# A change to a kernel

A Trainium2 kernel in raw Bass. Each change is traced through the code before it is run; then its result is given, and at the end why.

## The inputs

From the reference program:

~~~python
kernel_name = 'mk_cond_seq_d4_seqx_r4_98c09a'
~~~

The reference program's inputs, by name, type and shape:

~~~text
x: float32 [2, 1024, 256]
cond_1024: float32 [2, 256]
L0_cond_attention_weights: float32 [256, 16]
L0_cond_temperature: float32 [1, 1, 16]
L0_cond_values: float32 [256, 16, 64]
L0_cond_operator: float32 [1024, 256]
L0_cond_ff1: float32 [512, 256]
L0_cond_ff1_bias: float32 [1, 1, 256]
L0_cond_ff2: float32 [256, 256]
L0_cond_ff2_bias: float32 [1, 1, 256]
L0_cond_ln_gamma: float32 [256]
L0_cond_ln_beta: float32 [256]
L1_cond_norm1_w: float32 [256]
L1_cond_film1_w: float32 [256, 512]
L1_cond_film1_b: float32 [512]
L1_cond_q_w: float32 [256, 256]
L1_cond_q_b: float32 [256]
L1_cond_k_w: float32 [256, 256]
L1_cond_k_b: float32 [256]
L1_cond_v_w: float32 [256, 256]
L1_cond_v_b: float32 [256]
L1_cond_proj_w: float32 [256, 256]
L1_cond_proj_b: float32 [256]
L1_cond_norm2_w: float32 [256]
L1_cond_film2_w: float32 [256, 512]
L1_cond_film2_b: float32 [512]
L1_cond_mlp_w1: float32 [256, 1024]
L1_cond_mlp_b1: float32 [1024]
L1_cond_mlp_w2: float32 [1024, 256]
L1_cond_mlp_b2: float32 [256]
L2_cond_ln_g: float32 [256]
L2_cond_ln_b: float32 [256]
L2_cond_Wg: float32 [256, 256]
L2_cond_bg: float32 [256]
L2_cond_Wb: float32 [256, 256]
L2_cond_bb: float32 [256]
L2_cond_Wqkv: float32 [768, 256]
L2_cond_bqkv: float32 [768]
L2_cond_Wp: float32 [256, 256]
L2_cond_bp: float32 [256]
L2_cond_W1: float32 [1024, 256]
L2_cond_b1: float32 [1024]
L2_cond_W2: float32 [256, 1024]
L2_cond_b2: float32 [256]
L3_cond_W_ada: float32 [256, 256]
L3_cond_b_ada: float32 [256]
L3_cond_ln1_g: float32 [256]
L3_cond_ln1_b: float32 [256]
L3_cond_Wqkv: float32 [3072, 256]
L3_cond_qn_g: float32 [64]
L3_cond_qn_b: float32 [64]
L3_cond_kn_g: float32 [64]
L3_cond_kn_b: float32 [64]
L3_cond_Wout: float32 [256, 1024]
L3_cond_mlp_g: float32 [256]
L3_cond_mlp_b: float32 [256]
L3_cond_Wgate: float32 [8, 256]
L3_cond_fc1s: float32 [8, 1024, 256]
L3_cond_b1s: float32 [8, 1024]
L3_cond_fc2s: float32 [8, 256, 1024]
L3_cond_b2s: float32 [8, 256]
~~~

## The kernel

This version passes the check below. Parts that the changes do not touch are left out, as marked.

~~~python
from contextlib import ExitStack
import concourse.bass as bass
from concourse import mybir
F32 = mybir.dt.float32
F32R = mybir.dt.float32r
U32 = mybir.dt.uint32
I32 = mybir.dt.int32
ALU = mybir.AluOpType
ACT = mybir.ActivationFunctionType
AX = mybir.AxisListType
P = 128
B, S, D = 2, 1024, 256
T = B * S // P
TB = S // P
KF = D // P
C = 512
NC = B * S // C
TC = C // P
H = 16
class Semaphores:
    def __init__(self, nc):
        self.nc, self.held = nc, []
    def sem(self, name):
        self.held.append(self.nc.alloc_semaphore(name=name))
        return self.held[-1]
# ... lines 26 to 31 left out
class Stage:
    def __init__(self, nc, sems, name):
        self.nc, self.sems, self.name, self.ctx = nc, sems, name, ExitStack()
# ... lines 35 to 39 left out
    def sb(self, name, shape, dt=F32):
        return self.ctx.enter_context(self.nc.sbuf_tensor(f"{self.name}_{name}", shape, dt))
    def ps(self, name, shape=(P, C), dt=F32):
        return self.ctx.enter_context(self.nc.psum_tensor(f"{self.name}_{name}", list(shape), dt))
    def sem(self, name):
        return self.sems.sem(f"{self.name}_{name}")
    def block(self):
        return self.ctx.enter_context(self.nc.Block())
def load_and_turn(nc, sems, g, x):
    with Stage(nc, sems, "load") as s:
        banks = [s.ps(f"turned{i}") for i in range(8)]
        loaded = [s.sem(f"loaded{c}") for c in range(NC)]
        made, turned, copied = s.sem("made"), s.sem("turned"), s.sem("copied")
        X, xT, ident = g["X"], g["xT"], g["ident"]
# ... lines 54 to 81 left out
def layer0(nc, sems, g, w):
    EPS_ATT, EPS_LN = 1e-30, 1e-6
    FT = H * 64 // P
    with Stage(nc, sems, "l0") as s:
        X, xT = g["X"], g["xT"]
# ... lines 87 to 106 left out
        oT = s.sb("oT", [P, KF, C])
# ... lines 108 to 118 left out
        def _(sp):
            sp.dma_start(aw[:, :, :], w["aw"].rearrange("(k p) h -> p k h", p=P)).then_inc(awl, 16)
            sp.dma_start(temp[:, :], w["temp"].rearrange("a b h -> h (a b)"), allow_slow_non_contiguous=True).then_inc(awl, 16)
            loads = [(val, w["val"].rearrange("(k p) h d -> p k (h d)", p=P)),
# ... lines 123 to 182 left out
        def _(pe):
# ... lines 184 to 192 left out
            for c in range(NC):
# ... lines 194 to 215 left out
                for m in range(KF):
                    for k in range(2 * KF):
                        src = xT[:, k, cc] if k < KF else oT[:, k - KF, :]
# ... lines 219 to 228 left out
        def _(dve):
# ... lines 230 to 249 left out
            def rows(c):
                cc = slice(c * C, (c + 1) * C)
                at = c * C % S
# ... lines 253 to 288 left out
class NormTurn:
    def __init__(self, s, X, gain, shift, ident, banks, eps, mean=True, bufs=2, name="norm"):
        self.X, self.gain, self.shift, self.ident, self.banks = X, gain, shift, ident, banks
        self.eps, self.mean, self.bufs = eps, mean, bufs
        self.st, self.mv = s.sb(f"{name}_st", [P, T, 6]), s.sb(f"{name}_mv", [P, T, 2])
        self.rstd, self.sq = s.sb(f"{name}_rstd", [P, T]), s.sb(f"{name}_sq", [P, T])
        self.xn = s.sb(f"{name}_xn", [P, 2 * TC, D])
        self.out = s.sb(f"{name}_out", [P, bufs, KF, C])
        self.chain, self.inverse, self.root = s.sem(f"{name}_chain"), s.sem(f"{name}_inverse"), s.sem(f"{name}_root")
        self.normed, self.turned, self.ready = s.sem(f"{name}_normed"), s.sem(f"{name}_turned"), s.sem(f"{name}_ready")
        self.steps = 0
# ... lines 300 to 349 left out
def rows(ap):
# ... lines 351 to 361 left out
        one = s.sb("one", [P, 2, KF, B])
        bank = [s.ps(f"bank{i}") for i in range(2)]
        loaded, summed, ch = s.sem("loaded"), s.sem("summed"), s.sem("chain")
# ... lines 365 to 399 left out
                    step(dve.tensor_copy(g["shift"][:, i, k, :], raw[:, i, KF + k, :]))
def layer1_qkv(nc, sems, g, w):
    with Stage(nc, sems, "l1qkv") as s:
# ... lines 403 to 409 left out
        loaded, scaled, qks, qkc, vs, vc = (s.sem(n) for n in ("loaded", "bias_scaled", "qk_sum", "qk_copied",
# ... lines 411 to 478 left out
def layer1_attention(nc, sems, g, w):
    G = T // TC
    with Stage(nc, sems, "l1att") as s:
        X, qT, kT, v, ident = g["X"], g["qT"], g["kT"], g["v"], g["ident"]
# ... lines 483 to 485 left out
        pT = s.sb("pT", [P, 2, TB, C])
        oT = s.sb("oT", [P, KF, C])
        nmax, total, inv = (s.sb(n, [P, T]) for n in ("nmax", "total", "inv"))
        score = [s.ps(f"score{i}", (P, S)) for i in range(2)]
        ring = [s.ps(f"ring{i}") for i in range(2)]
        ob = [s.ps(f"out{i}") for i in range(KF)]
        (loaded, xbs, scores, maxes, exps, filled, emptied, outs, outc, inverse) = (s.sem(n) for n in (
            "loaded", "bias_added", "scores", "maxes", "exps", "ring_filled", "ring_emptied", "out_sum",
            "out_copied", "inverse"))
# ... lines 495 to 505 left out
        def _(pe):
            use = [0]
            def turn(t):
                pe.wait_ge(exps, t + 1)
                for half in range(2):
                    if use[0] >= 2:
                        pe.wait_ge(emptied, use[0] - 1)
                    for i in range(TC):
                        mm = pe.transpose(ring[use[0] % 2][:, i * P:(i + 1) * P],
                                          prob[:, t % 2, (half * TC + i) * P:(half * TC + i + 1) * P], ident[:, :])
                    mm.then_inc(filled, 1)
                    use[0] += 1
# ... lines 518 to 607 left out
def layer1_mlp(nc, sems, g, w):
    F = 4 * D // P
    with Stage(nc, sems, "l1mlp") as s:
        X = g["X"]
# ... lines 612 to 617 left out
        loaded, xbs, ups, upc, downs, downc = (s.sem(n) for n in ("loaded", "bias_added", "up_sum", "up_copied",
                                                                  "down_sum", "down_added"))
# ... lines 620 to 688 left out
class Turn:
    def __init__(self, s, jobs, ident, banks, name="turn"):
        self.jobs, self.ident, self.banks = jobs, ident, banks
        self.nat = [s.sb(f"{name}_nat{i}", [P, src.shape[0] // P, src.shape[1]]) for i, (src, _) in enumerate(jobs)]
        self.loaded = [s.sem(f"{name}_loaded{i}") for i in range(len(jobs))]
        self.turned, self.copied = s.sem(f"{name}_turned"), s.sem(f"{name}_copied")
        self.quads = [(i, q) for i, (src, _) in enumerate(jobs) for q in range(src.shape[0] * src.shape[1] // P // C)]
    def sp_load(self, sp):
        for i, (src, _) in enumerate(self.jobs):
# ... lines 698 to 716 left out
class Heads:
    LAG = 2
    def __init__(self, s, parts, V, out, ident, hd, vscale, seqs=1):
        self.s, self.parts, self.V, self.out, self.ident = s, parts, V, out, ident
        self.hd, self.vscale = hd, vscale
        self.reps = 2 if hd == 64 else 4
        self.passes = 2 if hd == 64 else 1
        self.cols = P // (64 if hd == 64 else 32)
        self.mw = P // self.cols
        self.K = s.sb("K", [P, 2, S], F32R)
        self.Q = s.sb("Q", [P, 2, self.passes, S], F32R)
        self.vs = s.sb("vs", [P, 2, TB, self.mw])
        self.prob = s.sb("prob", [P, 4, S])
        self.pT = s.sb("pT", [P, 2, TB, S])
        self.osb = s.sb("osb", [P, 2, S // self.cols])
        self.nmax, self.total, self.inv = (s.sb(n, [P, 4]) for n in ("nmax", "total", "inv"))
        self.score = [s.ps(f"score{i}", (P, S)) for i in range(2)]
        self.ring = [s.ps(f"ring{i}") for i in range(2)]
        self.ob = s.ps("out", (P, C))
        self.zeroed, self.seen = s.sem("zeroed"), s.sem("seen")
        self.loaded = [s.sem(f"loaded{i}") for i in range(2)]
        self.stored = [s.sem(f"stored{i}") for i in range(2)]
        (self.scores, self.maxes, self.exps, self.invs, self.scaled, self.turned, self.emptied_d, self.emptied_a,
         self.staged, self.outs, self.ocopied) = (s.sem(n) for n in (
             "scores", "maxes", "exps", "inverses", "scaled", "turned", "emptied_by_dve", "emptied_by_act",
             "v_staged", "out_sum", "out_copied"))
        kh, kl, qh, ql = parts
        if hd == 64:
            self.loads = [(self.K, None, 0, kh), (self.K, None, 64, kl), (self.Q, 0, 0, qh), (self.Q, 0, 64, qh),
                          (self.Q, 1, 0, ql), (self.Q, 1, 64, ql)]
        else:
            self.loads = [(self.K, None, 0, kh), (self.K, None, 16, kl), (self.K, None, 32, kh), (self.K, None, 48, kl),
                          (self.Q, 0, 0, qh), (self.Q, 0, 16, qh), (self.Q, 0, 32, ql), (self.Q, 0, 48, ql)]
    N = B * H
    @staticmethod
    def need(eng, sem, value):
        if not isinstance(value, int) or value > 0:
            eng.wait_ge(sem, value)
    def run(self, eng, head):
        head(0, 0, 0)
        head(1, 1, 0)
        with eng.Fori(1, self.N // 2) as i:
            head(2 * i, 0, i)
            head(2 * i + 1, 1, i)
        head(self.N, 0, self.N // 2)
    def sp_program(self, sp):
        def load(n, u, i):
            self.need(sp, self.scores, TB * (n - 1))
            for dst, ps, row, src in self.loads:
                d = dst[row:row + self.hd, u, :] if ps is None else dst[row:row + self.hd, u, ps, :]
                sp.dma_start(d.bitcast(F32), src[bass.ds(n, 1), :, :].rearrange("a d s -> (a d) s")).then_inc(self.loaded[u], 16)
        def store(n, u):
            for c in range(self.cols):
                w = S // self.cols
                sp.dma_start(self.out[bass.ds(n, 1), :, c * w:(c + 1) * w].rearrange("a d s -> (a d) s"),
                             self.osb[c * self.mw:c * self.mw + self.hd, u, :]).then_inc(self.stored[u], 16)
        if self.hd != 64:
            sp.wait_ge(self.zeroed, 3)
        for u in range(2):
            sp.sem_inc(self.stored[u], 16 * self.cols)
        load(0, 0, 0)
        def head(n, u, i):
            if not isinstance(n, int) or n + 1 < self.N:
                if isinstance(n, int):
                    load(n + 1, 1 - u, 0)
                else:
                    load(n + 1, 1 - u, i)
            if not isinstance(n, int) or n >= 2:
                self.need(sp, self.ocopied, n - 1)
                store(n - 2, u)
        head(0, 0, 0)
        head(1, 1, 0)
        with sp.Fori(1, self.N // 2 - 1) as i:
            head(2 * i, 0, i)
            head(2 * i + 1, 1, i)
        head(self.N - 2, 0, self.N // 2 - 1)
        head(self.N - 1, 1, self.N // 2 - 1)
        head(self.N, 0, self.N // 2)
        sp.wait_ge(self.ocopied, self.N)
        store(self.N - 1, 1)
        for u in range(2):
            sp.wait_ge(self.stored[u], 16 * self.cols * (self.N // 2 + 1))
    def pe_program(self, pe):
        mixes = {2: [0], 3: [1], 4: [2, 3], 5: [4], 6: [5, 6], 7: [7]}
        def head(n, u, i):
            end = isinstance(n, int) and n == self.N
            for t in range(TB):
                g = TB * n + t
                if not end:
                    if t == 0:
                        pe.wait_ge(self.loaded[u], (i + 1) * 16 * len(self.loads))
# ... lines 808 to 813 left out
                    mm.then_inc(self.scores, 1)
                before = not isinstance(n, int) or n >= 1
                if before or t >= self.LAG:
                    if not end or t < self.LAG:
                        pe.wait_ge(self.scaled, g - self.LAG + 1)
                        for half, emptied in enumerate((self.emptied_d, self.emptied_a)):
                            self.need(pe, emptied, g - self.LAG)
                            for k in range(TC):
                                kk = half * TC + k
                                mm = pe.transpose(self.ring[half][:, k * P:(k + 1) * P],
                                                  self.prob[:, (t - self.LAG) % 4, kk * P:(kk + 1) * P], self.ident[:, :])
                            mm.then_inc(self.turned, 1)
                if before and t in mixes:
                    if t == self.LAG:
                        pe.wait_ge(self.emptied_d, TB * n)
                        pe.wait_ge(self.emptied_a, TB * n)
                        pe.wait_ge(self.staged, n)
# ... lines 831 to 839 left out
    def dve_program(self, dve):
        for u in range(2):
            dve.memset(self.vs[:, u, :, :], 0.0).then_inc(self.zeroed, 1)
        if self.hd != 64:
            dve.memset(self.K[64:P, :, :].bitcast(F32), 0.0)
            dve.memset(self.Q[64:P, :, :, :].bitcast(F32), 0.0).then_inc(self.zeroed, 1)
        def head(n, u, i):
            end = isinstance(n, int) and n == self.N
            before = not isinstance(n, int) or n >= 1
            for t in range(TB):
                g = TB * n + t
                if not end:
                    dve.wait_ge(self.scores, g + 1)
                    self.need(dve, self.exps, g - 3)
                    dve.tensor_reduce(self.nmax[:, t % 4:t % 4 + 1], self.score[t % 2][:, :], AX.X, ALU.max,
                                      negate=True).then_inc(self.maxes, 1)
                if (before or t >= 1) and (not end or t < 1):
                    dve.wait_ge(self.exps, g)
                    self.need(dve, self.scaled, g - 4)
                    q = (t - 1) % 4
                    dve.reciprocal(self.inv[:, q:q + 1], self.total[:, q:q + 1]).then_inc(self.invs, 1)
                if (before or t >= self.LAG) and (not end or t < self.LAG):
                    self.empty(dve, n, u, t, g, 0)
        self.run(dve, head)
    def empty(self, eng, n, u, t, g, half):
        eng.wait_ge(self.turned, 2 * (g - self.LAG) + half + 1)
        mine = t >= self.LAG
        q = (t - self.LAG) % TB
        slot = u if mine else 1 - u
        if mine and t == self.LAG:
            self.need(eng, self.outs, n - 1)
        dst = self.pT[:, slot, half * TC:(half + 1) * TC, q * P:(q + 1) * P]
        src = self.ring[half][:, :].rearrange("p (k q) -> p k q", k=TC)
        if half == 0:
            eng.tensor_copy(dst, src).then_inc(self.emptied_d, 1)
        else:
            eng.activation(dst, src, ACT.Copy).then_inc(self.emptied_a, 1)
    def act_program(self, act):
        def head(n, u, i):
            end = isinstance(n, int) and n == self.N
            before = not isinstance(n, int) or n >= 1
            for t in range(TB):
                g = TB * n + t
                if not end:
                    act.wait_ge(self.maxes, g + 1)
                    self.need(act, self.turned, 2 * (g - 3))
                    q = t % 4
                    act.activation(self.prob[:, q, :], self.score[t % 2][:, :], ACT.Exp, bias=self.nmax[:, q:q + 1],
                                   accum_out=self.total[:, q:q + 1]).then_inc(self.exps, 1)
                if (before or t >= self.LAG) and (not end or t < self.LAG):
                    self.empty(act, n, u, t, g, 1)
                if t == 1 and (not isinstance(n, int) or n >= 2):
                    self.ocopy(act, n - 2, u, i)
            if end:
                self.ocopy(act, self.N - 1, 1, self.N // 2)
        self.run(act, head)
    def ocopy(self, act, n, u, i):
        act.wait_ge(self.outs, n + 1)
        act.wait_ge(self.stored[u], 16 * self.cols * i)
        act.activation(self.osb[:, u, :], self.ob[:, 0:S // self.cols], ACT.Copy).then_inc(self.ocopied, 1)
    def pool_program(self, pool):
        pool.wait_ge(self.zeroed, 2)
        def head(n, u, i):
            if isinstance(n, int) and n == self.N:
                return
            self.need(pool, self.outs, n - 1)
            pool.tensor_copy(self.vs[:, u, :, 0:self.hd],
                             self.V[:, bass.ds(n, 1), :, :].rearrange("p a k d -> p (a k) d")).then_inc(self.staged, 1)
            for t in range(TB):
                q = t % 4
                pool.wait_ge(self.invs, TB * n + t + 1)
                pool.sem_inc(self.seen, 1)
# ... lines 912 to 917 stand in the diff
        wgT, wbT = s.sb("wgT", [P, KF * D]), s.sb("wbT", [P, KF * D])
        bank = [s.ps(f"bank{i}") for i in range(4)]
        colb, rowb = s.ps("colb"), [s.ps(f"rowb{i}") for i in range(B)]
        turn = Turn(s, [(w["Wg"], wgT), (w["Wb"], wbT), (w["Wqkv"], g["w2qkvT"]), (w["Wp"], g["w2pT"])], ident, bank)
        condB = s.sb("condB", [P, KF, B, P])
        lg, lb, bg, bb = (s.sb(n, [P, KF]) for n in ("lg", "lb", "bg", "bb"))
        rlg, rlb, rbg, rbb = (s.sb(n, [P, D]) for n in ("rlg", "rlb", "rbg", "rbb"))
        gm, bt = s.sb("gm", [P, KF, B]), s.sb("bt", [P, KF, B])
        rg, rb_ = s.sb("rg", [P, B, D]), s.sb("rb", [P, B, D])
        loaded, spread, cols, rws, ch = (s.sem(n) for n in ("loaded", "spread", "cols", "rows", "chain"))
        block = s.block()
        @block.sync
        def _(sp):
            turn.sp_load(sp)
            for t_, n in ((lg, "lng"), (lb, "lnb"), (bg, "bg"), (bb, "bb")):
                sp.dma_start(t_[:, :], columns(w[n]), allow_slow_non_contiguous=True).then_inc(loaded, 16)
            for t_, n in ((rlg, "lng"), (rlb, "lnb"), (rbg, "bg"), (rbb, "bb")):
                sp.dma_start(t_[:, :], rows(w[n])).then_inc(loaded, 16)
        @block.tensor
        def _(pe):
            turn.pe_turn(pe)
            turn.wait_all(pe)
            pe.wait_ge(spread, 1)
            for i, wt in enumerate((wgT, wbT)):
# ... lines 942 to 947 left out
            for b in range(B):
                for i, wt in enumerate((wgT, wbT)):
                    for kf in range(KF):
                        mm = pe.matmul(rowb[b][:, i * D:(i + 1) * D], condB[:, kf, b, :], wt[:, kf * D:(kf + 1) * D],
# ... lines 952 to 954 left out
        def _(dve):
# ... lines 956 to 960 left out
            dve.tensor_copy(condB[:, :, :, :].rearrange("p k b m -> p (k b) m"),
                            condT[:, :, :].rearrange("p k b -> p (k b)").unsqueeze(2).broadcast_to([P, KF * B, P])).then_inc(spread, 1)
            turn.dve_copy(dve)
            dve.wait_ge(loaded, 128)
            dve.wait_ge(cols, 1)
            for k in range(KF):
                step(dve.tensor_scalar(gm[:, k, :], colb[:, k * B:(k + 1) * B], bg[:, k:k + 1], None, ALU.add))
                step(dve.tensor_scalar(bt[:, k, :], colb[:, (KF + k) * B:(KF + k + 1) * B], bb[:, k:k + 1], None, ALU.add))
                step(dve.tensor_scalar(g["gain2"][:, k, :], gm[:, k, :], lg[:, k:k + 1], None, ALU.mult))
                step(dve.scalar_tensor_tensor(g["shift2"][:, k, :], gm[:, k, :], lb[:, k:k + 1], bt[:, k, :],
                                              ALU.mult, ALU.add))
            for b in range(B):
                dve.wait_ge(rws, b + 1)
                step(dve.tensor_tensor(rg[:, b, :], rowb[b][:, 0:D], rbg[:, :], ALU.add))
                step(dve.tensor_tensor(rb_[:, b, :], rowb[b][:, D:2 * D], rbb[:, :], ALU.add))
                step(dve.tensor_tensor(g["rgain2"][:, b, :], rg[:, b, :], rlg[:, :], ALU.mult))
                step(dve.tensor_tensor(rg[:, b, :], rg[:, b, :], rlb[:, :], ALU.mult))
                step(dve.tensor_tensor(g["rshift2"][:, b, :], rg[:, b, :], rb_[:, b, :], ALU.add))
def layer2_qkv(nc, sems, g, w):
    HD = D // H
    with Stage(nc, sems, "l2qkv") as s:
        X, V, wT = g["X"], g["V2"], g["w2qkvT"]
# ... lines 983 to 989 left out
        loaded, sums, fulls, his, los, stored, vs, vc = (s.sem(n) for n in (
# ... lines 991 to 993 left out
        def _(sp):
            sp.dma_start(bc[:, :, :], w["bqkv"].rearrange("(m p c) -> p m c", p=P, c=3)).then_inc(loaded, 16)
            sp.dma_start(br[:, :], rows(w["bqkv"])).then_inc(loaded, 16)
            for c in range(NC):
                b, at = c * C // S, c * C % S
                sp.wait_ge(his, (c + 1) * 4)
                sp.wait_ge(los, (c + 1) * 4)
                for n in range(4):
                    qk, m = divmod(n, KF)
                    for part, src in enumerate((hi, lo)):
                        dst = g["parts2"][(1 - qk) * 2 + part]
                        h0 = b * H + m * (P // HD)
                        sp.dma_start(dst[h0:h0 + P // HD, :, at:at + C].rearrange("h d s -> (h d) s"),
                                     src[:, c % 2, n, :].bitcast(F32)).then_inc(stored, 16)
                sp.wait_ge(stored, (c + 1) * 8 * 16)
        @block.scalar
        def _(act):
# ... lines 1011 to 1019 left out
            for c in range(NC):
                nt.act_root(act, c)
                if c >= 2:
                    act.wait_ge(vs, (c - 1) * 2)
# ... lines 1024 to 1028 left out
        def _(pe):
            nt.pe_turn(pe, 0)
            for c in range(NC):
# ... lines 1032 to 1043 left out
                for t in range(TC):
# ... lines 1045 to 1048 left out
                    if t % 2:
                        mm.then_inc(vs, 1)
        @block.vector
        def _(dve):
            dve.wait_ge(loaded, 32)
            bv = br[:, 2:3 * D:3].rearrange("p (h d) -> p h d", h=H)
            def split(c):
                b = c * C // S
                for t in range(TC):
                    dve.wait_ge(vs, c * 2 + t // 2 + 1)
                    dve.tensor_tensor(V[:, b * H:(b + 1) * H, (c * TC + t) % TB, :],
                                      bank[6 + t // 2][:, (t % 2) * D:(t % 2 + 1) * D].rearrange("p (h d) -> p h d", h=H),
                                      bv, ALU.add).then_inc(vc, 1)
                if c >= 2:
                    dve.wait_ge(stored, (c - 1) * 8 * 16)
                for n in range(4):
                    dve.wait_ge(fulls, c * 4 + n + 1)
                    dve.tensor_copy(hi[:, c % 2, n, :], full[:, c % 2, n, :]).then_inc(his, 1)
                    dve.wait_ge(his, c * 4 + n + 1)
                    dve.tensor_tensor(lo[:, c % 2, n, :], full[:, c % 2, n, :], hi[:, c % 2, n, :].bitcast(F32),
                                      ALU.subtract).then_inc(los, 1)
            for c in range(NC):
                nt.dve_stats(dve, c)
                nt.dve_norm(dve, c)
# ... lines 1073 to 1081 stand in the diff
            heads.sp_program(sp)
        @block.tensor
        def _(pe):
            heads.pe_program(pe)
        @block.vector
        def _(dve):
            heads.dve_program(dve)
        @block.scalar
        def _(act):
            heads.act_program(act)
        @block.gpsimd
        def _(pool):
            heads.pool_program(pool)
def project_out(nc, sems, g, name, out, wT, hd, tail, bias=None, eps=None):
    J = H * hd // P
    HJ = P // hd
    with Stage(nc, sems, name) as s:
        X = g["X"]
        oT = s.sb("oT", [P, 2, J, C])
        bank = [s.ps(f"bank{i}") for i in range(4)]
        loaded = [s.sem(f"loaded{i}") for i in range(2)]
        bl, sums, added, xbs = (s.sem(n) for n in ("bias_loaded", "sums", "added", "bias_added"))
        if tail:
# ... lines 1105 to 1110 stand in the diff
        def _(sp):
            if tail:
                sp.dma_start(br[:, :], rows(bias)).then_inc(bl, 16)
            for c in range(NC):
                b, at = c * C // S, c * C % S
                if c >= 2:
# ... lines 1117 to 1127 stand in the diff
                        pe.wait_ge(added, (n - 3) * 2)
                    for j in range(J):
                        mm = pe.matmul(bank[n % 4][:, (t % 2) * D:(t % 2 + 1) * D], oT[:, c % 2, j, t * P:(t + 1) * P],
                                       wT[:, j * D:(j + 1) * D], start=j == 0, stop=j == J - 1)
                    if t % 2:
                        mm.then_inc(sums, 1)
        @block.vector
        def _(dve):
# ... lines 1136 to 1141 stand in the diff
            if tail:
                n = [0]
                def step(ins):
                    n[0] += 1
                    ins.then_inc(ch, 1)
                    dve.wait_ge(ch, n[0])
                dve.wait_ge(added, T)
                for t in range(T):
                    step(dve.bn_stats(st[:, t, :], X[:, t, :]))
                    step(dve.bn_aggr(mv[:, t, :], st[:, t, :]))
                step(dve.tensor_scalar(rstd[:, :], mv[:, :, 1], eps, None, ALU.add))
                dve.reciprocal(rstd[:, :], rstd[:, :]).then_inc(inverse, 1)
                dve.wait_ge(root, 1)
                for t in range(T):
                    b = t // TB
                    step(dve.tensor_scalar(xn[:, t, :], X[:, t, :], mv[:, t, 0:1], rstd[:, t:t + 1],
                                           ALU.subtract, ALU.mult))
                    step(dve.tensor_tensor(xn[:, t, :], xn[:, t, :], g["rgain2"][:, b, :], ALU.mult))
                    dve.tensor_tensor(xn[:, t, :], xn[:, t, :], g["rshift2"][:, b, :], ALU.add).then_inc(normed, 1)
        if tail:
# ... lines 1162 to 1173 left out
def layer3_prepare(nc, sems, g, w):
    HD = 64
    with Stage(nc, sems, "l3p") as s:
        ident, condT = g["ident"], g["condT"]
        waT = s.sb("waT", [P, KF * D])
        bank = [s.ps(f"bank{i}") for i in range(4)]
        colb, gateb = s.ps("colb"), s.ps("gateb")
        turn = Turn(s, [(w["Wada"], waT), (w["Wqkv"], g["w3qkvT"]), (w["Wout"], g["w3oT"])], ident, bank)
# ... lines 1182 to 1185 left out
        loaded, silus, cols, gates, ch = (s.sem(n) for n in ("loaded", "silu", "cols", "gate_turned", "chain"))
        block = s.block()
        @block.sync
        def _(sp):
            turn.sp_load(sp)
# ... lines 1191 to 1193 left out
            for i, n in enumerate(("qng", "qnb", "kng", "knb")):
# ... lines 1195 to 1199 left out
        def _(act):
            act.activation(sc[:, :, :], condT[:, :, :], ACT.Silu).then_inc(silus, 1)
            act.wait_ge(loaded, NL)
            act.activation(g["headln"][:, 0:2], g["headln"][:, 0:2], ACT.Copy, scale=HD ** -0.5).then_inc(silus, 1)
        @block.tensor
        def _(pe):
            turn.pe_turn(pe)
            turn.wait_all(pe)
# ... lines 1208 to 1218 left out
        def _(dve):
# ... lines 1220 to 1225 left out
            turn.wait_all(dve)
# ... lines 1227 to 1238 left out
def layer3_qkv(nc, sems, g, w):
    HD, QK, J = 64, 2 * H * 64, 4
    with Stage(nc, sems, "l3qkv") as s:
        X, V, wT, ident = g["X"], g["V3"], g["w3qkvT"], g["ident"]
# ... lines 1243 to 1250 left out
        (sums, copied, squared, vs, vc, ch, inverse, root, normed, turned, fulls, his, los) = (s.sem(n) for n in (
            "qk_sum", "qk_copied", "squared", "v_sum", "v_copied", "chain", "inverse", "root", "normed", "turned",
            "full", "hi", "lo"))
        stored = [s.sem(f"stored{j}") for j in range(J)]
        block = s.block()
        @block.sync
        def _(sp):
            for tt in range(T):
                b, at = tt // TB, tt % TB * P
                for j in range(J):
                    n = tt * J + j
                    for part, src, made in ((0, hi, his), (1, lo, los)):
                        sp.wait_ge(made, n + 1)
                        dst = g["parts3"][(2 if j < J // 2 else 0) + part]
                        n0 = b * H + (j % 2) * 8
                        sp.dma_start(dst[n0:n0 + 8, :, at:at + P].rearrange("(j a) d s -> (a d) j s", a=2),
                                     src[:, j, :].bitcast(F32).rearrange("p (j s) -> p j s", j=4)).then_inc(stored[j], 16)
            for j in range(J):
                sp.wait_ge(stored[j], T * 32)
        @block.tensor
        def _(pe):
# ... lines 1272 to 1274 left out
            def turn(tt):
                pe.wait_ge(normed, tt + 1)
                for j in range(J):
                    n = tt * J + j
                    if n >= 2:
                        pe.wait_ge(fulls, n - 1)
                    for i in range(4):
                        mm = pe.transpose(bank[n % 2][:, i * P:(i + 1) * P], xn[:, (j * 4 + i) * P:(j * 4 + i + 1) * P],
                                          ident[:, :])
                    mm.then_inc(turned, 1)
            for tt in range(T + 1):
                if tt < T:
                    c, t = divmod(tt, TC)
                    for j in range(J + 2):
                        if tt >= 1:
                            if j < J:
                                pe.wait_ge(squared, (tt - 1) * J + j + 1)
                            else:
                                pe.wait_ge(vc, (tt - 1) * 2 + j - J + 1)
# ... lines 1294 to 1296 left out
                        mm.then_inc(sums if j < J else vs, 1)
# ... lines 1298 to 1300 left out
        def _(act):
# ... lines 1302 to 1304 left out
            for tt in range(T):
# ... lines 1306 to 1308 left out
                for j in range(J):
                    act.wait_ge(sums, tt * J + j + 1)
                    act.activation(qk[:, tt % 2, j * C:(j + 1) * C], bank[2 + j][:, :], ACT.Copy).then_inc(copied, 1)
# ... lines 1312 to 1314 left out
                for i in range(2):
                    act.wait_ge(vs, tt * 2 + i + 1)
                    n0 = b * H + i * 8
# ... lines 1318 to 1367 left out
def layer3_choose(nc, sems, g, out):
    with Stage(nc, sems, "choose") as s:
        X, ident = g["X"], g["ident"]
# ... lines 1371 to 1376 left out
        mx, tot = s.sb("mx", [P, T]), s.sb("tot", [P, T])
        gate = s.sb("gate", [P, E, T])
        same, below, tmp = s.sb("same", [P, P]), s.sb("below", [P, P]), s.sb("tmp", [P, P])
        G, hit, gt, eq, rank, sel, pos = (s.sb(n, [P, P]) for n in ("G", "hit", "gt", "eq", "rank", "sel", "pos"))
        zero = s.sb("zero", [P, P])
        cnt, off, need = s.sb("cnt", [P, 2]), s.sb("off", [P, 4]), s.sb("need", [P, 1])
# ... lines 1383 to 1532 left out
def layer3_experts(nc, sems, g, w, out):
    F = 4 * D // P
    with Stage(nc, sems, "moe") as s:
        ident, idx, cgate = g["ident"], g["idx"], g["cgate"]
# ... lines 1537 to 1544 left out
        wl, bl, gl = ([s.sem(f"{n}{i}") for i in range(2)] for n in ("weights", "biases", "gathered"))
        (wturned, wcopied, tturned, gts, ups, gelus, downs, biased, gated, scattered) = (s.sem(n) for n in (
# ... lines 1547 to 1551 left out
        def _(sp):
            for e in range(E):
# ... lines 1554 to 1562 left out
                sp.dma_start(b2[:, u, :], rows(w["b2"][e, :])).then_inc(bl[u], 16)
        @block.gpsimd
        def _(pool):
            def gather(e):
# ... lines 1567 to 1569 left out
                for h in range(CT):
                    pool.indirect_dma_start(tok[:, u, h, :], None, g["tokn"],
                                            bass.IndirectOffsetOnAxis(ap=idx[:, e, h:h + 1], axis=0)).then_inc(gl[u], 16)
# ... lines 1573 to 1583 left out
        def _(pe):
            def weights(e):
                u = e % 2
                pe.wait_ge(wl[u], 32 * (e // 2 + 1))
                for q in range(QW):
# ... lines 1589 to 1591 left out
                    for j in range(4):
                        if q < 4:
                            c, r = divmod(4 * q + j, F)
                            src = n1[:, u, r, c * P:(c + 1) * P]
                        else:
                            c, r = divmod(4 * (q - 4) + j, KF)
                            src = n2[:, u, r, c * P:(c + 1) * P]
# ... lines 1599 to 1653 left out
        def _(dve):
            def weights(e):
# ... lines 1656 to 1658 left out
                for q in range(QW):
                    n = e * QW + q
                    dst = w1T[:, u, q * C:(q + 1) * C] if q < 4 else w2T[:, u, (q - 4) * C:(q - 3) * C]
                    dve.wait_ge(wturned, n + 1)
                    dve.tensor_copy(dst, wb[n % 3][:, :]).then_inc(wcopied, 1)
            weights(0)
            for e in range(E):
# ... lines 1666 to 1672 left out
                for h in range(CT):
# ... lines 1674 to 1676 left out
                    dve.tensor_scalar(res[:, u, h, :], res[:, u, h, :], cgate[:, e, h:h + 1], None, ALU.mult).then_inc(gated, 1)
# ... lines 1678 to 1688 left out
def build(nc, d, out):
# ... lines 1690 to 1693 left out
    def dram(name, shape):
        return nc.dram_tensor(name, shape, F32).ap()
    with ExitStack() as always:
        def sb(ctx, name, shape, dt=F32):
            g[name] = ctx.enter_context(nc.sbuf_tensor(name, shape, dt))
        g = {}
        sb(always, "X", [P, T, D])
        sb(always, "ident", [P, P])
# ... lines 1702 to 1706 left out
        with Semaphores(nc) as sems, ExitStack() as c:
            sb(c, "gain", [P, 2, KF, B])
            sb(c, "shift", [P, 2, KF, B])
            layer1_film(nc, sems, g, w[1])
            with ExitStack() as c2:
                sb(c2, "qT", [P, KF, B * S])
                sb(c2, "kT", [P, KF, B * S])
                sb(c2, "v", [P, T, D])
                layer1_qkv(nc, sems, g, w[1])
                layer1_attention(nc, sems, g, w[1])
            layer1_mlp(nc, sems, g, w[1])
        with Semaphores(nc) as sems, ExitStack() as c:
            for name, shape in (("w2qkvT", [P, KF * 3 * D]), ("w2pT", [P, KF * D]), ("gain2", [P, KF, B]),
                                ("shift2", [P, KF, B]), ("rgain2", [P, B, D]), ("rshift2", [P, B, D]),
# ... lines 1721 to 1730 stand in the diff
                                ("gain3", [P, KF, B]), ("shift3", [P, KF, B]), ("cgate", [P, E, CT])):
                sb(c, name, shape)
            sb(c, "idx", [P, E, CT], U32)
            g["parts3"] = [dram(n, (B * H, 64, S)) for n in ("l3_k_hi", "l3_k_lo", "l3_q_hi", "l3_q_lo")]
            o3 = dram("l3_heads_out", (B * H, 64, S))
            g["tokn"] = dram("tokens_normed", (B * S, D))
            with ExitStack() as c1:
                sb(c1, "w3oT", [P, H * 64 // P * D])
                with ExitStack() as c2:
                    sb(c2, "V3", [P, B * H, TB, 64])
                    with ExitStack() as c3:
# ... lines 1742 to 1748 stand in the diff
def kernel(**inputs):
    import numpy as np
    import concourse.bacc as bacc
    from concourse.bass_utils import run_bass_kernel_spmd
    nc = bacc.Bacc("TRN2", target_bir_lowering=False, num_devices=1)
    names = ["x", "cond_1024"] + [f"L{i}_cond_{name}" for i in range(4) for name in SHORT[i].values()]
    arrays, d = {}, {}
    for name in names:
        a = np.ascontiguousarray(inputs[name])
        arrays[f"in_{name}"] = a
# ... lines 1759 to 1763 left out
~~~

## The check

Each version is built for the chip and then run in the instruction-level simulator with its race detector on. The run must end, and the outputs must be finite and agree with the reference within bounds. A version can fail by a data race, a semaphore race, a deadlock, NaN or inf, wrong values, a read of memory that it has not written, or a refusal by the build. The simulator fills memory that was never written with NaN and refuses most reads of bytes that still belong to an earlier tile.

## Change 1, to the kernel above

~~~diff
--- before.py
+++ after.py
@@ -912,6 +912,174 @@
                 pool.tensor_scalar(self.prob[:, q, :], self.prob[:, q, :], self.inv[:, q:q + 1], self.vscale,
                                    ALU.mult, ALU.mult).then_inc(self.scaled, 1)
         self.run(pool, head)
+class NarrowHeads:
+    LAG = 2
+    N = B * H
+    SLOTS = 4
+    GROUPS = 4
+    W = S // GROUPS
+    def __init__(self, s, parts, V, out, ident, hd, vscale):
+        self.V, self.out, self.ident, self.hd, self.vscale = V, out, ident, hd, vscale
+        self.rows = 4 * hd
+        self.mw = P // self.GROUPS
+        self.K, self.Q = s.sb("K", [P, self.SLOTS, S], F32R), s.sb("Q", [P, self.SLOTS, S], F32R)
+        self.vs = s.sb("vs", [P, self.SLOTS, TB, self.mw])
+        self.pT = s.sb("pT", [P, 4, S])
+        self.osb = s.sb("osb", [P, 2, self.W])
+        self.mx = s.sb("mx", [P, 2, TB, 2])
+        self.nm = s.sb("nm", [P, TB])
+        self.parts_nm = s.sb("nm_parts", [P, 2 * TB], F32R)
+        self.shift = s.sb("shift", [2 * TB, P], F32R)
+        self.rowb = [s.ps(f"rowb{i}") for i in range(2)]
+        self.turnb = s.ps("turnb")
+        self.score = [s.ps(f"score{i}", (P, S)) for i in range(2)]
+        self.ob = s.ps("out")
+        self.loaded = [s.sem(f"loaded{i}") for i in range(self.SLOTS)]
+        self.stored = [s.sem(f"stored{i}") for i in range(2)]
+        (self.constants, self.cleared, self.staged, self.rowsums, self.maxes, self.negated, self.chain, self.split,
+         self.turned, self.shifts, self.shifted, self.scores, self.exps, self.mixed, self.ocopied, self.seen) = (s.sem(n) for n in (
+             "constants", "shift_cleared", "v_staged", "row_scores", "half_maxima", "negated", "hi_part", "split",
+             "maxima_turned", "shift_copied", "shift_in_stack", "scores", "exps", "mixed", "out_copied", "seen"))
+        kh, kl, qh, ql = parts
+        self.loads = [(self.K, i, src) for i, src in enumerate((kh, kl, kh, kl))] + \
+                     [(self.Q, i, src) for i, src in enumerate((qh, qh, ql, ql))]
+    def need(self, eng, sem, value):
+        if not isinstance(value, int) or value > 0:
+            eng.wait_ge(sem, value)
+    def run(self, eng, turn):
+        for n in (-2, -1, 0, 1):
+            turn(n, n - 2, 0)
+        loops = (self.N - 2) // 4
+        with eng.Fori(0, loops) as i:
+            for j in range(4):
+                turn(4 * i + j + 2, j, i)
+        for n in range(4 * loops + 2, self.N + 1):
+            turn(n, n - 4 * loops - 2, loops)
+    def there(self, n):
+        return not isinstance(n, int) or 0 <= n < self.N
+    def sp_program(self, sp):
+        def load(n, j, i):
+            u = (j + 2) % 4
+            self.need(sp, self.scores, TB * (n - 3))
+            for dst, r, src in self.loads:
+                sp.dma_start(dst[r * self.hd:(r + 1) * self.hd, u, :].bitcast(F32),
+                             src[bass.ds(n, 1), :, :].rearrange("a d s -> (a d) s")).then_inc(self.loaded[u], 16)
+        def turn(n, j, i):
+            if self.there(n + 2):
+                load(n + 2, j + 2, i)
+            if self.there(n - 1):
+                self.need(sp, self.ocopied, n)
+                for c in range(self.GROUPS):
+                    sp.dma_start(self.out[bass.ds(n - 1, 1), :, c * self.W:(c + 1) * self.W].rearrange("a d s -> (a d) s"),
+                                 self.osb[c * self.mw:c * self.mw + self.hd + 1, (j + 1) % 2, :]).then_inc(
+                                     self.stored[(j + 1) % 2], 16)
+            if self.there(n + 1):
+                sp.wait_ge(self.shifts, n + 2)
+                for r in range(2):
+                    sp.dma_start(self.Q[self.rows + r:self.rows + r + 1, (j + 3) % 4, :].bitcast(F32),
+                                 self.shift[r * TB:(r + 1) * TB, :].bitcast(F32)).then_inc(self.shifted, 16)
+        self.run(sp, turn)
+        for u in range(2):
+            sp.wait_ge(self.stored[u], 16 * self.GROUPS * self.N // 2)
+    def pe_program(self, pe):
+        def row_scores(n, j, i, t):
+            u = (j + 2) % 4
+            if t == 0:
+                pe.wait_ge(self.loaded[u], ((j + 2) // 4 + i + 1) * 16 * len(self.loads))
+                pe.wait_ge(self.cleared, n + 1)
+            for c in range(2):
+                m = 2 * (TB * n + t) + c
+                self.need(pe, self.maxes, m - 1)
+                pe.matmul(self.rowb[c][:, :], self.Q[:, u, t * P:(t + 1) * P], self.K[:, u, c * C:(c + 1) * C],
+                          start=True, stop=True).then_inc(self.rowsums, 1)
+        def turn(n, j, i):
+            u = (j + 2) % 4
+            for k in range(TB):
+                g = TB * n + k
+                ahead = 1 if k < 4 else 2
+                if self.there(n + ahead):
+                    row_scores(n + ahead, j + ahead, i, (k + 4) % TB)
+                if self.there(n):
+                    if k == 0:
+                        pe.wait_ge(self.shifted, 32 * (n + 1))
+                    self.need(pe, self.exps, g - 1)
+                    for c in range(2):
+                        mm = pe.matmul(self.score[k % 2][:, c * C:(c + 1) * C], self.K[:, u, k * P:(k + 1) * P],
+                                       self.Q[:, u, c * C:(c + 1) * C], start=True, stop=True)
+                    mm.then_inc(self.scores, 1)
+                if self.there(n + 1) and k == 4:
+                    pe.wait_ge(self.split, n + 2)
+                    pe.transpose(self.turnb[0:2 * TB, 0:P], self.parts_nm[:, :].bitcast(F32), self.ident[:, :]).then_inc(self.turned, 1)
+                mine = n if k >= self.LAG else n - 1
+                if self.there(mine):
+                    v = u if k >= self.LAG else (u + 3) % 4
+                    kk = (k - self.LAG) % TB
+                    pe.wait_ge(self.exps, g - self.LAG + 1)
+                    if kk == 0:
+                        pe.wait_ge(self.staged, mine + 1)
+                        self.need(pe, self.ocopied, mine)
+                    for c in range(self.GROUPS):
+                        mm = pe.matmul(self.ob[c * self.mw:(c + 1) * self.mw, 0:self.W], self.vs[:, v, kk, :],
+                                       self.pT[:, kk % 4, c * self.W:(c + 1) * self.W], start=kk == 0, stop=kk == TB - 1)
+                    mm.then_inc(self.mixed, 1)
+        self.run(pe, turn)
+    def dve_program(self, dve):
+        for u in range(self.SLOTS):
+            dve.memset(self.vs[:, u, :, :], 1.0 / self.vscale)
+        dve.memset(self.K[self.rows:P, :, :].bitcast(F32), 0.0)
+        dve.memset(self.Q[self.rows:P, :, :].bitcast(F32), 0.0).then_inc(self.chain, 1)
+        dve.wait_ge(self.chain, 1)
+        dve.memset(self.K[self.rows:self.rows + 2, :, :].bitcast(F32), 1.0).then_inc(self.constants, 1)
+        def turn(n, j, i):
+            for k in range(TB):
+                ahead = 1 if k < 4 else 2
+                if self.there(n + ahead):
+                    t, buf = (k + 4) % TB, (j + ahead) % 2
+                    for c in range(2):
+                        dve.wait_ge(self.rowsums, 2 * (TB * (n + ahead) + t) + c + 1)
+                        dve.tensor_reduce(self.mx[:, buf, t, c:c + 1], self.rowb[c][:, :], AX.X, ALU.max).then_inc(self.maxes, 1)
+                if self.there(n + 1) and k == 3:
+                    dve.wait_ge(self.maxes, 2 * TB * (n + 2))
+                    dve.tensor_reduce(self.nm[:, :], self.mx[:, (j + 1) % 2, :, :], AX.X, ALU.max, negate=True).then_inc(self.negated, 1)
+                    dve.wait_ge(self.negated, n + 2)
+                    self.need(dve, self.turned, n + 1)
+                    dve.tensor_copy(self.parts_nm[:, 0:TB], self.nm[:, :]).then_inc(self.chain, 1)
+                    dve.wait_ge(self.chain, n + 3)
+                    dve.tensor_tensor(self.parts_nm[:, TB:2 * TB], self.nm[:, :], self.parts_nm[:, 0:TB].bitcast(F32),
+                                      ALU.subtract).then_inc(self.split, 1)
+                if self.there(n + 1) and k == 4:
+                    dve.wait_ge(self.turned, n + 2)
+                    self.need(dve, self.shifted, 32 * (n + 1))
+                    dve.tensor_copy(self.shift[:, :], self.turnb[0:2 * TB, 0:P]).then_inc(self.shifts, 1)
+        self.run(dve, turn)
+    def act_program(self, act):
+        def turn(n, j, i):
+            for k in range(TB):
+                g = TB * n + k
+                if self.there(n):
+                    act.wait_ge(self.scores, g + 1)
+                    self.need(act, self.mixed, g - 3)
+                    act.activation(self.pT[:, k % 4, :], self.score[k % 2][:, :], ACT.Exp).then_inc(self.exps, 1)
+                if self.there(n - 1) and k == self.LAG - 1:
+                    act.wait_ge(self.mixed, TB * n)
+                    o = (j + 1) % 2
+                    self.need(act, self.stored[o], 16 * self.GROUPS * (2 * i + (j + 1) // 2))
+                    act.activation(self.osb[:, o, :], self.ob[:, 0:self.W], ACT.Copy).then_inc(self.ocopied, 1)
+        self.run(act, turn)
+    def pool_program(self, pool):
+        pool.wait_ge(self.constants, 1)
+        def turn(n, j, i):
+            if self.there(n + 2):
+                u = j % 4
+                self.need(pool, self.scores, TB * (n - 1))
+                pool.sem_inc(self.seen, 1)
+                self.need(pool, self.staged, n + 2)
+                pool.memset(self.Q[self.rows:self.rows + 2, u, :].bitcast(F32), 0.0).then_inc(self.cleared, 1)
+                self.need(pool, self.mixed, TB * (n - 1))
+                pool.wait_ge(self.cleared, n + 3)
+                pool.tensor_copy(self.vs[:, u, :, 0:self.hd],
+                                 self.V[:, bass.ds(n + 2, 1), :, :].rearrange("p a k d -> p (a k) d")).then_inc(self.staged, 1)
+        self.run(pool, turn)
 def layer2_prepare(nc, sems, g, w):
     with Stage(nc, sems, "l2p") as s:
         ident, condT = g["ident"], g["condT"]
@@ -1073,9 +1241,9 @@
                 if c >= 1:
                     split(c - 1)
             split(NC - 1)
-def heads_stage(nc, sems, g, name, parts, V, out, hd, vscale):
+def heads_stage(nc, sems, g, name, form, parts, V, out, hd, vscale):
     with Stage(nc, sems, name) as s:
-        heads = Heads(s, parts, V, out, g["ident"], hd, vscale)
+        heads = form(s, parts, V, out, g["ident"], hd, vscale)
         block = s.block()
         @block.sync
         def _(sp):
@@ -1105,6 +1273,8 @@
             br = s.sb("br", [P, D])
             st, mv, rstd = s.sb("st", [P, T, 6]), s.sb("mv", [P, T, 2]), s.sb("rstd", [P, T])
             xn = s.sb("xn", [P, T, D])
+            sT = s.sb("sT", [P, 2, J, C])
+            inverted, divided = s.sem("sums_inverted"), s.sem("divided")
             ch, inverse, root, normed, pl = (s.sem(n) for n in ("chain", "inverse", "root", "normed", "pool"))
         block = s.block()
         @block.sync
@@ -1117,11 +1287,20 @@
                     sp.wait_ge(sums, (c - 1) * 2)
                 for j in range(J):
                     n0 = b * H + j * HJ
-                    sp.dma_start(oT[:, c % 2, j, :], out[n0:n0 + HJ, :, at:at + C].rearrange("h d s -> (h d) s")).then_inc(loaded[c % 2], 16)
+                    if not tail:
+                        sp.dma_start(oT[:, c % 2, j, :], out[n0:n0 + HJ, :, at:at + C].rearrange("h d s -> (h d) s")).then_inc(loaded[c % 2], 16)
+                        continue
+                    for h in range(HJ):
+                        sp.dma_start(oT[h * hd:(h + 1) * hd, c % 2, j, :], out[n0 + h, 0:hd, at:at + C]).then_inc(loaded[c % 2], 16)
+                        sp.dma_start(sT[h * hd:(h + 1) * hd, c % 2, j, :],
+                                     out[n0 + h, hd:hd + 1, at:at + C].broadcast_to([hd, C])).then_inc(loaded[c % 2], 16)
         @block.tensor
         def _(pe):
             for c in range(NC):
-                pe.wait_ge(loaded[c % 2], (c // 2 + 1) * 16 * J)
+                if tail:
+                    pe.wait_ge(divided, (c + 1) * J)
+                else:
+                    pe.wait_ge(loaded[c % 2], (c // 2 + 1) * 16 * J)
                 for t in range(TC):
                     n = c * 2 + t // 2
                     if n >= 4 and t % 2 == 0:
@@ -1136,6 +1315,14 @@
             if tail:
                 dve.wait_ge(xbs, T)
             for t in range(T):
+                if tail and t % TC == 0:
+                    c = t // TC
+                    dve.wait_ge(loaded[c % 2], (c // 2 + 1) * 32 * J * HJ)
+                    dve.reciprocal(sT[:, c % 2, :, :], sT[:, c % 2, :, :]).then_inc(inverted, 1)
+                    dve.wait_ge(inverted, c + 1)
+                    for j in range(J):
+                        dve.tensor_tensor(oT[:, c % 2, j, :], oT[:, c % 2, j, :], sT[:, c % 2, j, :],
+                                          ALU.mult).then_inc(divided, 1)
                 dve.wait_ge(sums, t // 2 + 1)
                 dve.tensor_tensor(X[:, t, :], bank[t // 2 % 4][:, (t % 2) * D:(t % 2 + 1) * D], X[:, t, :],
                                   ALU.add).then_inc(added, 1)
@@ -1721,10 +1908,10 @@
                                 ("V2", [P, B * H, TB, D // H])):
                 sb(c, name, shape)
             g["parts2"] = [dram(n, (B * H, D // H, S)) for n in ("l2_k_hi", "l2_k_lo", "l2_q_hi", "l2_q_lo")]
-            o2 = dram("l2_heads_out", (B * H, D // H, S))
+            o2 = dram("l2_heads_out", (B * H, D // H + 1, S))
             layer2_prepare(nc, sems, g, w[2])
             layer2_qkv(nc, sems, g, w[2])
-            heads_stage(nc, sems, g, "l2h", g["parts2"], g["V2"], o2, D // H, D ** -0.5)
+            heads_stage(nc, sems, g, "l2h", NarrowHeads, g["parts2"], g["V2"], o2, D // H, D ** -0.5)
             project_out(nc, sems, g, "l2o", o2, g["w2pT"], D // H, True, w[2]["bp"], 1e-5)
         with Semaphores(nc) as sems, ExitStack() as c:
             for name, shape in (("wgateT", [P, KF * E]), ("mlpg", [P, KF]), ("mlpb", [P, KF]), ("headln", [P, 4]),
@@ -1742,7 +1929,7 @@
                         sb(c3, "w3qkvT", [P, KF * 3 * H * 64])
                         layer3_prepare(nc, sems, g, w[3])
                         layer3_qkv(nc, sems, g, w[3])
-                    heads_stage(nc, sems, g, "l3h", g["parts3"], g["V3"], o3, 64, 1.0)
+                    heads_stage(nc, sems, g, "l3h", Heads, g["parts3"], g["V3"], o3, 64, 1.0)
                 project_out(nc, sems, g, "l3o", o3, g["w3oT"], 64, False)
             layer3_choose(nc, sems, g, rows_out)
             layer3_experts(nc, sems, g, w[3], rows_out)
~~~

### Trace

1. The hunks in order.
 - New class `NarrowHeads`: K/Q F32R [P,4,S], `vs` [P,4,8,32], `pT`, `osb`, `mx`, `nm`, `nm_parts`, `shift`. Banks: `rowb` x2, `turnb`, `score` x2, `out`. It adds 22 semaphores and programs for five engines.
 - `heads_stage` takes `form`.
 - `project_out` tail gains `sT` (16 KiB), `inverted`, `divided`, per-head loads into `oT`/`sT`, a PE wait on `divided`, and a DVE reciprocal and multiply.
 - `o2` grows to 17 rows per head; layer 2 uses `NarrowHeads`, layer 3 `Heads`.

2. Space. PSUM: 2 + 1 + 2*2 + 1 = 8 banks, each matmul output at most 512 fp32 inside one bank. SBUF: `pT` falls from 64 to 16 KiB and the 16 KiB `prob` goes, while K and Q reach 16 KiB each, so the heads stage shrinks. `sT` is 2*2*512*4 = 8 KiB, not the 16 KiB of step 1, in a modest stage.

3. Arithmetic. Rows are kh,kl,kh,kl against qh,qh,ql,ql, giving (kh+kl)(qh+ql). K rows 64:66 are 1.0, rows 66:128 are zero, and Q rows 64 and 65 carry the negated maximum as hi and lo. `score` is [key, query], so the shift falls on the query, as needed. `vs` columns 16:32 hold 1/vscale = 16, so row 16 of each group is 16*total. Dividing by it gives vscale*V/total, the same scale as `Heads`.

4. Head and slot indices. `run` uses n = 4i+j+2 and u = (j+2)%4 = n%4. Prologue n=-2 has j=-4; `loops` = 30//4 = 7 covers n = 2..29; the tail is 30, 31, 32 with j = 0, 1, 2 and i = 7. Symbolic trips touch at most n+2 = 31. Loaded count for head m is (m//4+1)*128, and each head issues 8 loads of 16. Head 0 calls with j'=-2, giving 128; head 31 gives 8*128 = 1024. Both agree.

5. Slot reuse. `load(n)` waits `scores` >= 8(n-3), the last score of head n-4; its row scores precede that in PE order, and the Trainium skill's TensorE page says matmuls complete in program order. Pool clears rows 64:66 for head n+2 after `scores` >= 8(n-1), the end of head n-2, same slot. `vs` is overwritten after `mixed` >= 8(n-1). All are exact.

6. Can the shift DMA overwrite Q rows while row scores read them? SP waits `shifts` >= n+2. DVE increments it at k=4, after `maxes` >= 16(n+2) at k=3. Head n+1 has t=0..3 in turn n-1 (k=4..7) and t=4..7 in turn n (k=0..3), so all 16 half-maxima are in. PE waits `shifted` >= 32(n+1) before head n's scores: two DMAs of 16 per head, exact. DVE waits the same count before rewriting `shift`. The order closes.

7. Shape of that DMA: destination [1,1024] in one partition, source [8,128] over eight. Element counts agree at 1024, and row-major order gives query t*128+p, as the transpose lays out `nm`. Whether the builder demands equal shapes is not shown by these lines; the Trainium skill does not say. This stays a small open risk.

8. DVE hazards. `chain` is 1 after setup; for n=-1 the copy makes 2 and the wait is n+3 = 2. `nm` is waited through `negated`. `parts_nm` rewrite waits `turned` >= n+1. `mx` buffer (j+ahead)%2 follows head parity, and its old contents were consumed before `negated` was met. The initial `vs` and K memsets carry no increment, but VectorE's queue is strict FIFO and the later Q memset carries `chain`. Pool and PE reach them through `constants`, `cleared` and `staged`.

9. Score and mix rings. `score[k%2]` reuse needs exp of tile g-2: `exps` >= g-1. Mix of g-2 waits `exps` >= g-1. `pT[k%4]` reuse needs mix of g-4: `mixed` >= g-3. At n=32, k=0,1 wait 255 and 256, and 256 exps exist. `rowb[c]` rewrite needs `maxes` >= m-1, the count after m-2. `ob` groups lie in four quadrants, each with its own `start`, so the PSUM page's zero regions do not meet. ACT reads `ob` after `mixed` >= 8n, and PE restarts only after `ocopied` >= mine. No bank is met by two engines at once.

10. `stored` waits: head 0 (j=-1) 0, head 1 (j=0,i=0) 0, head 2 (j=1) 64, head 3 64, head 4 (j=3) 128, head 31 (j=2,i=7) 64*15 = 960. Each equals the earlier stores of that parity. Head 1's wait in the loop has value 0 from a register, where `Heads` pre-incremented by 64. A >= 0 wait is met at once, and no store of that parity has been issued. SP ends at 64*32//2 = 1024, exact.

11. Is there a cycle? Turn n: SP loads n+2 (needs end of turn n-2), stores n-1 (needs ACT k=1), then waits `shifts` (DVE k=4). PE k=4 needs that load, `cleared` n+3 (pool needs `staged` of n+1 and old scores) and `split` from DVE k=3; nothing there needs SP's later items. ACT at k=1 waits `mixed` 8n, which PE issues at k=1 after `exps` >= 8n, already given. PE k=2 needs `ocopied` n, which follows. Turn n+1 k=0 needs `shifted`, SP's last item of turn n. No cycle. First trip: PE turn -2 does only k=4..7 on head 0, loaded in SP turn -2.

12. Operand rules. Engine accesses start at partitions 0, 64 or the 32-multiples of `ob`; starts such as 16, 48 and 65 occur only in DMAs. Pool touches SBUF only. Transpose in, identity and out are all fp32, with output [16,128]. `shift` and `parts_nm` are written as F32R by DVE. Exp without a bias has a counterpart in the Silu line.

13. `project_out` tail: J=2, HJ=8, so 32 DMAs of 16 give 512 per chunk, and the wait is 32*2*8 = 512, then 1024. Slot reuse at c>=2 waits `sums` >= (c-1)*2; those matmuls came after `divided`, so `sT` reads are over too. The in-place reciprocal is waited by `inverted` >= c+1. PE waits `divided` >= (c+1)*2. DVE adds chunk c-1 before dividing c, and PE's `added` waits refer to earlier chunks, so no cycle. Row 16 is stored because the store covers `hd + 1` partitions. The [1,C] to [hd,C] broadcast is on the source, which the DMA page permits.

14. Weighing: every count is exact and no fault was found. The riskiest new access is the shift DMA into Q rows 64 and 65, closed by `sp.wait_ge(self.shifts, n + 2)` and `pe.wait_ge(self.shifted, 32 * (n + 1))`. Remaining doubt is a builder objection to the reshaping DMA, or a detector view of the zero-valued wait. A pass is expected.

Verdict before the run: it passes the check (chance of passing: 80 in 100).

### Result

The version passed the check.

## Why change 1 passed

A near version failed with a data race:

~~~text
RaceCondition: Serialization hazard (Pool instruction with Q7 core 0 writing SBUF partitions 64-79 then Pool instruction with Q7 core 4 writing SBUF partitions 64-79): the earlier instruction is Pool instruction #93 and engine Pool is only synchronized with Pool instructions through #92 when the current instruction issues; two Q7 cores both reading, or both writing, the same 16 SBUF partitions at the same time can corrupt data and hang the Pool engine (seen on trn2 hardware). Make the Pool engine wait for the earlier instruction's completion before it issues the current one.
Earlier instruction:
[cut]
~~~

From that version to this one:

~~~diff
--- before.py
+++ after.py
@@ -938,7 +938,7 @@
         self.stored = [s.sem(f"stored{i}") for i in range(2)]
         (self.constants, self.cleared, self.staged, self.rowsums, self.maxes, self.negated, self.chain, self.split,
-         self.turned, self.shifts, self.shifted, self.scores, self.exps, self.mixed, self.ocopied) = (s.sem(n) for n in (
+         self.turned, self.shifts, self.shifted, self.scores, self.exps, self.mixed, self.ocopied, self.seen) = (s.sem(n) for n in (
              "constants", "shift_cleared", "v_staged", "row_scores", "half_maxima", "negated", "hi_part", "split",
-             "maxima_turned", "shift_copied", "shift_in_stack", "scores", "exps", "mixed", "out_copied"))
+             "maxima_turned", "shift_copied", "shift_in_stack", "scores", "exps", "mixed", "out_copied", "seen"))
         kh, kl, qh, ql = parts
         self.loads = [(self.K, i, src) for i, src in enumerate((kh, kl, kh, kl))] + \
@@ -976,5 +976,4 @@
             if self.there(n + 1):
                 sp.wait_ge(self.shifts, n + 2)
-                sp.wait_ge(self.rowsums, 2 * TB * (n + 2))
                 for r in range(2):
                     sp.dma_start(self.Q[self.rows + r:self.rows + r + 1, (j + 3) % 4, :].bitcast(F32),
@@ -1074,6 +1073,9 @@
                 u = j % 4
                 self.need(pool, self.scores, TB * (n - 1))
+                pool.sem_inc(self.seen, 1)
+                self.need(pool, self.staged, n + 2)
                 pool.memset(self.Q[self.rows:self.rows + 2, u, :].bitcast(F32), 0.0).then_inc(self.cleared, 1)
                 self.need(pool, self.mixed, TB * (n - 1))
+                pool.wait_ge(self.cleared, n + 3)
                 pool.tensor_copy(self.vs[:, u, :, 0:self.hd],
                                  self.V[:, bass.ds(n + 2, 1), :, :].rearrange("p a k d -> p (a k) d")).then_inc(self.staged, 1)
~~~

The place most likely to break is two neighbouring Pool instructions whose operands start at different partitions. `pool.memset(self.Q[self.rows:self.rows + 2, u, :]...)` starts at 4*16 = 64, so Q7 core 0 serves 64-79. `pool.tensor_copy(self.vs[:, u, :, 0:self.hd], ...)` starts at 0, so core 4 serves 64-79. The bytes differ, but the partitions are shared.

The deciding rule comes from the message: two cores both reading or both writing the same 16 partitions at once is a hazard. The Trainium skill's GPSIMD reference adds that consecutive Pool instructions are no barrier between cores.

The passing version closes both directions. `pool.wait_ge(self.cleared, n + 3)` holds the copy until the memset for head n+2, the (n+3)th, is complete. `self.need(pool, self.staged, n + 2)` holds each memset until the earlier n+2 copies are complete.

The near version had neither wait. Its message names core 0 writing, then core 4 writing. The likely pair is therefore memset then copy, since the operands are cut. The reverse pair is not run on its own. `Heads` was protected because its Pool compute operands all start at partition 0, so a given core always keeps the same partitions.

On a chip. No chip run of this version is shown, and a pass in the simulator leaves that open.

The trace in hindsight. The forecast was right, but the trace never tested the place that mattered. Step 5 checked Pool's waits on `scores` and `mixed`, and step 11 used `staged` only to look for a cycle. Step 12 listed 0 and 64 among the engines' start partitions and passed Pool with "Pool touches SBUF only"; both are true, but it did not map the Q7 cores from Pool's two starts. Step 14 therefore named the shift DMA as riskiest, though the near version failed on the Pool pair.

One number is false: step 1's "`sT` (16 KiB)". It is 2*2*512*4 = 8192 bytes, 8 KiB, as step 2 corrected. The other counts recompute as written.

The result settles step 7's doubt about the [8,128] to [1,1024] DMA and step 10's zero-valued wait, as far as build and simulator go.

To carry over. When a change adds a Pool compute instruction whose operand starts at another partition than its Pool neighbours', map the Q7 cores from each start, and look for a completion wait in both directions, loop-around included, even where the buffers differ.
